# A change to a kernel

A Trainium2 kernel in raw Bass for eight cores. Each change is traced through the code before it is run; then its result is given, and at the end why.

## The inputs

From the reference program:

~~~python
kernel_name = 'mk_decoder_preln_d2_seqx_r8_5d44d4'
~~~

The reference program's inputs, by name, type and shape, before any split over the cores:

~~~text
x: float32 [128, 64, 128]
ctx_1024: float32 [128, 64, 128]
L0_attn_Wq: float32 [128, 128]
L0_attn_Wk: float32 [128, 128]
L0_attn_Wv: float32 [128, 128]
L0_attn_Wo: float32 [128, 128]
L0_xattn_igate_w: float32 [8, 384]
L0_xattn_igate_b: float32 [8]
L0_xattn_fgate_w: float32 [8, 384]
L0_xattn_fgate_b: float32 [8]
L0_xattn_ln_scale: float32 [128]
L0_ffn_gate_w: float32 [8, 128]
L0_ffn_W1: float32 [8, 192, 128]
L0_ffn_W2: float32 [8, 128, 96]
L0_ffn_Ws1: float32 [384, 128]
L0_ffn_Ws2: float32 [128, 192]
L1_attn_ln_gamma: float32 [128]
L1_attn_ln_beta: float32 [128]
L1_attn_Wq: float32 [128, 128]
L1_attn_bq: float32 [128]
L1_attn_Wk: float32 [128, 128]
L1_attn_bk: float32 [128]
L1_attn_Wv: float32 [128, 128]
L1_attn_bv: float32 [128]
L1_attn_Wo: float32 [128, 128]
L1_attn_bo: float32 [128]
L1_xattn_Wq: float32 [128, 128]
L1_xattn_bq: float32 [128]
L1_xattn_Wk: float32 [128, 128]
L1_xattn_bk: float32 [128]
L1_xattn_Wv: float32 [128, 128]
L1_xattn_bv: float32 [128]
L1_xattn_Wo: float32 [128, 128]
L1_xattn_bo: float32 [128]
L1_ffn_wg1: float32 [128, 32]
L1_ffn_bg1: float32 [32]
L1_ffn_wg2: float32 [32, 40]
L1_ffn_bg2: float32 [40]
L1_ffn_We: float32 [20, 128, 128]
L1_ffn_be: float32 [20, 128]
~~~

## The kernel

This version passes the check below. Parts that the changes do not touch are left out, as marked.

~~~python
import concourse.bass as bass
from concourse import mybir
from contextlib import ExitStack
fp32 = mybir.dt.float32
bf16 = mybir.dt.bfloat16
ALU = mybir.AluOpType
ACT = mybir.ActivationFunctionType
AX = mybir.AxisListType
CORES = 8
P = 128
SEQ = 64
BPT = P // SEQ
D = 128
LN_EPS = 1e-5
TG = 2
NB = TG * BPT
TOK = TG * P
WARM_START = 16
def only(n, count):
    return (n,) if 0 <= n < count else ()
class Stage:
    pass
class Bank:
    def __init__(self, ap):
        self.ap, self.left = ap, None
    def claim(self, pe):
        if self.left:
            pe.wait_ge(*self.left)
class Idle:
    def __init__(self, g):
        self.zeros, self.set = g.sb("idle_zeros", [P, P], bf16), g.sem("idle_set")
    def setup_pool(self, pool):
        pool.memset(self.zeros[:, :], 0.0).then_inc(self.set, 1)
    def work(self, pe, bank, count):
        if count:
            bank.claim(pe)
        for _ in range(count):
            pe.matmul(bank.ap, self.zeros[:, :], self.zeros[:, :].unsqueeze(1).to_broadcast([P, 4, P]), start=True, stop=True)
class Tables:
    EXP_LN, SILU, GELU = "natural_log_exp_and_others", "silu_and_others", "gelu_and_others"
# ... lines 41 to 46 left out
class LayerNorm:
    def __init__(self, g, name, tiles, by_pool=(), twice=False):
# ... lines 49 to 57 left out
        self.step, self.root_step = g.sem(name + "_step"), g.sem(name + "_root_step")
# ... lines 59 to 69 left out
    def roots(self, act, first):
        q = slice(first, first + TG)
        while self.rooted in self.by_pool:
            self.rooted += 1
        self.tables.use(act, Tables.EXP_LN)
        act.wait_ge(self.step, 2 * TG * (self.rooted + 1))
        act.activation(self.log[:, 0, q], self.mv[:, q, 1], ACT.Ln, bias=self.eps[:, 0:1]).then_inc(self.root_step, 1)
        if self.twice:
            act.activation(self.log[:, 1, q], self.mv[:, q, 1], ACT.Ln, bias=self.eps[:, 1:2], scale=1.0 + LN_EPS).then_inc(self.root_step, 1)
        act.wait_ge(self.root_step, self.steps_before(self.rooted) + self.roots_of)
        act.activation(self.rstd[:, :, q], self.log[:, :, q], ACT.Exp, scale=-0.5).then_inc(self.root_step, 1)
        self.rooted += 1
    def powers(self, pool, first, call):
        q = slice(first, first + TG)
        v = self.v
        step = self.steps_before(call)
# ... lines 86 to 98 left out
    def scale(self, n):
# ... lines 100 to 102 left out
def linear_attention(g):
    HD = 8
    NH = D // HD
    KVW = D + NH
    EVERY = 2
    NORM, PROJECT, ROPE, SUMS, OUT, WEIGH, FINAL, ADD = 1, 2, 3, 4, 5, 6, 7, 8
    N = g.tiles // TG
# ... lines 110 to 119 left out
    qT = g.sb("la_qT", [D, TOK])
    kvm = g.sb("la_kvm", [D, TG, BPT, KVW])
    den = g.sb("la_den", [P, TG, NH])
    at = g.sb("la_at", [P, TG, D])
# ... lines 124 to 128 left out
    xnT_ps, qT_ps, y_ps = (b.ap[:, 0:TOK] for b in (xnT_b, qT_b, y_b))
    o_ps = o_b.ap[:, 0:TG * KVW].rearrange("p (t n) -> p t n", t=TG)
    (ones_set, xn_done, xnT_ready, xnT_done, qkv_done, rope_ab, rope_sum, v_done, qk_done, kv_sum, kvm_done, qT_ready,
     qT_done, o_done, den_step, at_done, atT_ready, atT_done, y_done, x_new) = (
# ... lines 133 to 137 left out
    s.added = lambda j: EVERY * j + ADD
    def group(t, lag):
        return only((t - lag) // EVERY, N) if (t - lag) % EVERY == 0 else ()
# ... lines 141 to 217 left out
    def act(act, t):
# ... lines 219 to 242 left out
        for j in group(t, ROPE):
# ... lines 244 to 247 left out
            for h in range(BPT):
                r = slice(SEQ * h, SEQ * h + SEQ)
                act.activation(vo[r, :, h, 0:D], qkv_ps[r, :, 2 * D:3 * D], ACT.Copy).then_inc(v_done, 1)
    def pool(pool, t):
        normalise(pool, t, range(BY_DVE, N))
        for j in group(t, ROPE):
# ... lines 254 to 256 left out
            pool.tensor_tensor(av, av, bv[:, :, ::-1], ALU.add).then_inc(rope_sum, 1)
    def dve(dve, t):
        for j in group(t, ADD):
            rows = g.x[:, TG * j:TG * j + TG, :]
            dve.wait_ge(y_done, j + 1)
            dve.tensor_tensor(rows, rows, y_ps.rearrange("p (t d) -> p t d", t=TG), ALU.add).then_inc(x_new, 1)
        for j in group(t, WEIGH):
# ... lines 264 to 266 left out
            dve.tensor_scalar(den[:, :, :], o_ps[:, :, D:KVW], 1e-6, None, ALU.add).then_inc(den_step, 1)
# ... lines 268 to 270 left out
            dve.tensor_tensor(at[:, :, :].rearrange("p t (h e) -> p t h e", h=NH),
                              o_ps[:, :, 0:D].rearrange("p t (h e) -> p t h e", h=NH),
                              den[:, :, :].unsqueeze(3).to_broadcast([P, TG, NH, HD]), ALU.mult).then_inc(at_done, 1)
# ... lines 274 to 277 left out
        for j in group(t, ROPE):
# ... lines 279 to 283 left out
            for to, angles in ((ra, rope_c), (rb, rope_s)):
                dve.tensor_tensor(to[:, :, :], qkv_ps[:, :, 0:2 * D], angles[:, :].unsqueeze(1).to_broadcast([P, TG, 2 * D]),
                                  ALU.mult).then_inc(rope_ab, 1)
        for j in group(t, OUT):
            dve.wait_ge(kv_sum, j + 1)
            if j >= 1:
                dve.wait_ge(o_done, j)
            dve.tensor_tensor(kvm[:, :, :, :], kv_ps, kv_mask[:, :].unsqueeze(1).unsqueeze(1).to_broadcast([D, TG, BPT, KVW]),
                              ALU.mult).then_inc(kvm_done, 1)
# ... lines 293 to 353 stand in the diff
            for h2 in range(2):
# ... lines 355 to 394 stand in the diff
            if j >= 2:
# ... lines 396 to 439 stand in the diff
                act.wait_ge(gates_ready, j)
                act.wait_ge(kE_done, 2 * j)
# ... lines 442 to 486 stand in the diff
            if j == 0:
                pe.wait_ge(casts_done, 2)
                pe.wait_ge(g.mid, 16)
# ... lines 490 to 497 stand in the diff
            f1.claim(pe)
            for k in range(TG):
                mm = pe.transpose(qT_ps[:, P * k:P * k + P], q_tok[:, k, :], g.ident[:, :])
            mm.then_inc(qT_in_ps, 1)
            f1.left = (qT_done, j + 1)
        for j in prepared(t, "k_turn"):
            if j == 0:
                pe.wait_ge(g.ctx_in, 16 * g.CTX_LOADS)
            f1.claim(pe)
            for k in range(NB):
                mm = pe.transpose(kT_ps[:, SEQ * k:SEQ * k + SEQ], g.ctx_rows[0:SEQ, NB * j + k, :], g.ident[0:SEQ, 0:SEQ])
            mm.then_inc(kT_in_ps, 1)
            f1.left = (kT_done, j + 1)
# ... lines 511 to 517 stand in the diff
        dve.wait_ge(den_step, 3 * j + 1)
        dve.tensor_tensor(den[:, :, :], sums, den[:, :, :], ALU.max).then_inc(den_step, 1)
        dve.wait_ge(den_step, 3 * j + 2)
        dve.tensor_scalar(den[:, :, :], den[:, :, :], 1e-6, None, ALU.add).then_inc(den_step, 1)
        dve.wait_ge(den_step, 3 * j + 3)
        dve.reciprocal(den[:, :, :], den[:, :, :]).then_inc(h_done, 1)
        dve.wait_ge(h_done, 2 * j + 1)
# ... lines 525 to 540 stand in the diff
                dve.scalar_tensor_tensor(out=hn[:, k, :], in0=h[:, u, k, :], scalar=ln_h.mean(k), in1=lns[:, :],
                                         op0=ALU.subtract, op1=ALU.mult).then_inc(hn_done, 1)
            for k in range(TG):
                dve.wait_ge(hn_done, TG * j + k + 1)
                op = dve.scalar_tensor_tensor(out=g.x[:, TG * j + k, :], in0=hn[:, k, :], scalar=ln_h.scale(k),
                                              in1=g.x[:, TG * j + k, :], op0=ALU.mult, op1=ALU.add)
            op.then_inc(x_new, 1)
        for j in prepared(t, "stats"):
            dve.wait_ge(*x_ready(j))
            ln.statistics(dve, group_rows(g, j))
# ... lines 551 to 557 stand in the diff
                dve.wait_ge(qT_in_ps, j)
            for k in range(TG):
                n = TG * j + k
# ... lines 561 to 582 stand in the diff
            dve.tensor_tensor(floor[:, :], cs[:, :], cm[:, :], ALU.add).then_inc(gate_step, 1)
    s.pe, s.act, s.pool, s.dve, s.setup_pool = pe, act, pool, dve, setup_pool
    return s
def router(g, name, hidden, x_ready, warm):
    if hidden:
        ROOTS, NORM, TURN, COPY, HIDDEN, GELU, LOGITS, BEST, EXP, SECOND, WEIGHTS = 0, 1, 1, 2, 2, 3, 3, 4, 4, 5, 6
    else:
        ROOTS, NORM, TURN, COPY, LOGITS, BEST, EXP, SECOND, WEIGHTS = 1, 2, 3, 4, 5, 6, 7, 7, 8
    N, EVERY = g.tiles // TG, 4
# ... lines 592 to 594 left out
    E = 20 if hidden else 8
# ... lines 596 to 598 left out
    wgate, first = g.c[name + "_gate"], g.c[name + "_first"]
# ... lines 600 to 612 left out
    f0, f1 = g.front
# ... lines 614 to 616 left out
    xn_done, tr_ready, xT_done, h_ready, h_done, lg_ready, lg_done, top_step, ex_ready, ex_done, rw_done = (
        g.sem(f"{name}_{k}") for k in ("xn_done", "tr_ready", "xT_done", "h_ready", "h_done", "lg_ready", "lg_done",
# ... lines 619 to 623 left out
    steps = [0]
    def group(t, lag):
        return only((t - lag) // EVERY, N) if (t - lag) % EVERY == 0 else ()
# ... lines 627 to 693 left out
    def then(dve, op):
        steps[0] += 1
        op.then_inc(top_step, 1)
        dve.wait_ge(top_step, steps[0])
    def dve_first(dve, t):
        for b in block(t, WEIGHTS):
# ... lines 700 to 703 left out
            dve.tensor_tensor(rw[:, BT * b:BT * b + BT, 0:E], pick[:, 0, :, :], over_experts(den[:, :]),
                              ALU.mult).then_inc(rw_done, 1)
            dve.wait_ge(rw_done, b + 1)
    def dve(dve, t):
# ... lines 708 to 716 left out
        for b in block(t, BEST):
            dve.wait_ge(lg_ready, b + 1)
            if hidden:
                dve.tensor_tensor(lg[:, :, :], lg_ps, bg2.unsqueeze(1).to_broadcast([P, BT, E]), ALU.add).then_inc(lg_done, 1)
# ... lines 721 to 734 left out
    return s
def silu_experts(g, router, x_ready):
    N, E, UNITS = g.tiles // TG, 8, 8
    SILU, HIDDEN, WEIGHT, WEIGH, DOWN, HB = 1, 2, 3, 4, 5, 4
# ... lines 739 to 745 stand in the diff
    xT, rw9 = g.xT["r0"], g.rw["r0"]
    sel = g.sb("se_sel16", [PARTS_END, UNITS, P], bf16)
    rw = g.sb("se_rw", [PARTS_END, 2, TOK], bf16)
    rest = g.sb("se_rest", [E + 1, TOK])
# ... lines 750 to 753 left out
    up_b, b_b, out_b = g.main[0:UP], g.main[3:5], g.main[5]
    f0 = g.front[0]
    rw_ps = f0.ap[0:E + 1, 0:TOK]
    turn_b = lambda k: f0 if k < N - 1 else out_b
    out_ps = out_b.ap[:, 0:TOK]
    (cleared, casts_done, rwT_ready, rw_part, up_ready, b_ready, silu_done, hid_done, hw_done, part_done, yT_done,
     y_ready, x_new) = (g.sem("se_" + k) for k in (
# ... lines 761 to 770 left out
    def group(t, lag):
        return only((t - lag) // UNITS, N) if (t - lag) % UNITS == 0 else ()
    def act(act, t):
        for k in range(3):
            if t == CASTS[k]:
# ... lines 776 to 778 left out
                act.activation(sel[PARTS[k], :, :], sel32, ACT.Copy).then_inc(casts_done, 1)
        for k in group(t, OUT):
# ... lines 781 to 783 left out
            act.activation(yT[:, :], out_ps, ACT.Copy).then_inc(yT_done, 1)
# ... lines 785 to 797 left out
    def pe(pe, t):
        for n in only(t, ALL):
            k, unit = n // UNITS, n % UNITS
            bank = up_b[n % UP]
# ... lines 802 to 820 left out
        for n in only(t - WEIGHT, ALL):
            k, unit = n // UNITS, n % UNITS
            bank = b_b[n % 2]
# ... lines 824 to 871 left out
def softmax_attentions(g, x_ready):
    G, M, HD = 4, 4, 8
    H, W = G * M, M * SEQ
    HB, VW = H // 2, HD + 1
    OWN = g.tiles // TG
# ... lines 877 to 880 left out
    MAX, EXP, TURN, VALUES = 1, 2, 3, 5
    WEIGH, FINAL, ADD = 9, 10, 11
    SCALE = 1.0 / HD ** 0.5
    s = Stage()
    causal = lambda j: j < OWN
# ... lines 886 to 889 left out
    s.added = lambda j: starts[OWN + j] + ADD
    W_ = {n: {k: g.c[f"{n}_{k}"] for k in ("wqk", "wv", "wo", "bo", "cols")} for n in ("sa", "xa")}
# ... lines 892 to 896 left out
    cm = g.sb("at_cm16", [P, SEQ], bf16)
# ... lines 898 to 904 left out
    VBS = 3
    vB = g.sb("at_vB", [P, VBS, NB, HB, 2 * VW])
# ... lines 907 to 910 left out
    at = g.sb("at_at", [P, TG, D])
    atT = g.sb("at_atT", [D, TOK])
    s_b, pT_b, at_b = g.main[0:4], g.main[4], g.main[5]
    f0, f1 = g.front
# ... lines 915 to 928 left out
    before = lambda j: x_ready(j) if causal(j) else (x_new, j - OWN + 1)
    by_row = lambda m: m.rearrange("p (b s) -> p b s", b=NB)
# ... lines 931 to 933 left out
    def group(t, lag):
        return (starts.index(t - lag),) if t - lag in starts else ()
# ... lines 936 to 941 left out
    def setup_pool(pool):
# ... lines 943 to 945 left out
        for half in range(2):
            ones = vB[SEQ * half:SEQ * half + SEQ, :, :, :, VW * half + HD:VW * half + VW]
# ... lines 948 to 984 left out
    def act(act, t):
# ... lines 986 to 992 left out
        for j in other(t, -3):
            act.wait_ge(qk_ready, j + 1)
            act.wait_ge(s_ready, 2 * PPG * (j - 1))
            for k in range(2):
                act.activation(ra[:, j % 2, k, :], f1.ap[:, TOK * k:TOK * k + TOK], ACT.Identity,
                               bias=W_["xa"]["cols"][:, k:k + 1]).then_inc(qk_out, 1)
# ... lines 999 to 1029 left out
    def pe(pe, t):
# ... lines 1031 to 1080 left out
        for j in own(t, -1) + other(t, -4):
            bank = f1 if causal(j) else f0
# ... lines 1083 to 1131 left out
    def rotate(dve, j, part):
        bank, dst, ready, done = ((f1, ra[:, j % 2], qk_ready, qk_out), (f0, rb, qk2_ready, rb_done))[part]
# ... lines 1134 to 1203 left out
def linear_experts(g, router, out_tokens):
    E, C = 20, 4
    CH = E // C
    BY_ACT, BY_DVE = (1, 3), (0, 2, 4)
    N = g.tiles
    EARLY = 3
    PAIR, BIAS, FOLD, ADD = 3, 5, 5, 6
    HURRIED, LAST = N - 2, N - 1
# ... lines 1212 to 1222 left out
    def tile(t, lag=0):
        return only((t - lag) // 2, N) if (t - lag) % 2 == 0 else ()
    def group(t, lag):
        return only((t - lag) // (2 * TG), N // TG) if (t - lag) % (2 * TG) == 0 else ()
# ... lines 1227 to 1248 left out
    def pe(pe, t):
        for n, c in products(t):
            bank = e_b(n, c)
# ... lines 1252 to 1293 left out
    def dve(dve, t):
        for n in tile(t, PAIR):
            p = prod[:, n % 2, :, :]
            if n == HURRIED:
                dve.wait_ge(act_prod, n * 2 + 2)
                dve.wait_ge(dve_prod, n * 3 + 3)
                dve.tensor_tensor(p[:, 4, :], p[:, 3, :], p[:, 4, :], ALU.add).then_inc(pair_done, 1)
            if n == LAST:
                dve.wait_ge(dve_prod, n * 3 + 3)
                dve.tensor_tensor(p[:, 4, :], p[:, 2, :], p[:, 4, :], ALU.add).then_inc(pair_done, 1)
        for n, c in products(t - 1):
            if c in BY_DVE:
# ... lines 1306 to 1310 left out
                dve.tensor_tensor(prod[:, n % 2, c, :].rearrange("p (e d) -> p e d", e=C),
                                  e_b(n, c).ap.rearrange("p (e d) -> p e d", e=C),
                                  rw[:, n, C * c:C * c + C].unsqueeze(2).to_broadcast([P, C, D]), ALU.mult).then_inc(dve_prod, 1)
        for n in tile(t, FOLD):
            q, sum_ = part[:, n % 2, :], acc[:, n % 2, :]
            if n == LAST:
# ... lines 1317 to 1319 left out
                dve.tensor_tensor(p[:, 4, :], p[:, 3, :], p[:, 4, :], ALU.add).then_inc(pair_done, 1)
                dve.wait_ge(pair_done, 3)
            dve.wait_ge(acc_done, n * 4 + 4)
            if n == LAST:
                dve.tensor_tensor(sum_, sum_, p[:, 4, :], ALU.add).then_inc(pair_done, 1)
                dve.wait_ge(pair_done, 4)
            dve.tensor_tensor(q, sum_[:, 0:2 * D], sum_[:, 2 * D:4 * D], ALU.add).then_inc(fold_done, 1)
            dve.wait_ge(fold_done, n * 2 + 1)
            dve.tensor_tensor(q[:, 0:D], q[:, 0:D], q[:, D:2 * D], ALU.add).then_inc(fold_done, 1)
        for n in tile(t, ADD):
# ... lines 1330 to 1332 left out
            dve.tensor_tensor(q[:, 0:D], b_b.ap[:, 0:D], q[:, 0:D], ALU.add).then_inc(part_done, 1)
            dve.wait_ge(part_done, n + 1)
            dve.tensor_tensor(g.x[:, n, :], g.x[:, n, :], q[:, 0:D], ALU.add).then_inc(x_new, 1)
    s.pe, s.act, s.dve, s.pool, s.sync = pe, act, dve, pool, sync
    return s
# ... lines 1338 to 1345 stand in the diff
}
def unpacked(g, tile, keys, shapes):
    at = 0
    for key in keys:
        shape = shapes[key]
# ... lines 1351 to 1360 left out
def decoder_kernel(nc, w, shapes, x_tokens, ctx_tokens, ctx_rows, out_tokens, tiles):
    g = Stage()
    with ExitStack() as held:
        g.tiles = tiles
        g.sb = lambda name, shape, dt=fp32: held.enter_context(nc.sbuf_tensor(name, shape, dt))
        g.sem = lambda name: held.enter_context(nc.semaphore(name))
# ... lines 1367 to 1370 left out
        g.rw = {"r0": g.sb("r0_rw", [P, tiles, 9])}
        g.xT = {"r0": g.sb("r0_xT", [D, tiles * P])}
        g.ident16 = g.sb("ident16", [P, P], bf16)
        g.c = {}
        packs = {n: g.sb("pack_" + n, list(w[n].shape)) for n in PACKS}
        for n, keys in PACKS.items():
            unpacked(g, packs[n], keys, shapes)
        g.ident = g.c["ident"]
        psum = held.enter_context(nc.psum_tensor("psum", [P, 8, 512], fp32))
        banks = [Bank(psum[:, k, :]) for k in range(8)]
        g.main_all, g.main, g.front = psum, banks[0:6], banks[6:8]
        g.x_in = [g.sem(f"x_in{j}") for j in range(tiles // TG)]
        g.first, g.early, g.mid, g.late, g.last = (g.sem(n + "_in") for n in PACKS)
# ... lines 1384 to 1390 stand in the diff
        g.idle = Idle(g)
        g.ln_eps, g.eps_set = g.sb("ln_eps", [P, 2]), g.sem("eps_set")
        r0 = router(g, "r0", False, lambda j: ml.x_ready(j), warm=(0, 0, 4, 4))
        se = silu_experts(g, r0, lambda j: ml.x_ready(j))
        at = softmax_attentions(g, se.x_ready)
# ... lines 1396 to 1403 stand in the diff
        g.rw["r1"] = g.sb("r1_rw", [P, tiles, 20])
        g.xT["r1"] = g.sb("r1_xT", [D, tiles * P])
        r1 = router(g, "r1", True, at.x_ready, warm=(0, 2, 2, 9))
        le = linear_experts(g, r1, out_tokens)
# ... lines 1408 to 1415 stand in the diff
        order = [la, ml, r0, se, at, r1, le]
        late_order = [la, ml, r0, se, at, le, r1]
        ticks = range(-1, start[le] + 2 * tiles + 6)
        with nc.Block() as blk:
            @blk.sync
            def _(sp):
                for j in range(tiles // TG):
# ... lines 1423 to 1430 stand in the diff
                le.sync(sp)
            @blk.scalar
            def _(act):
                act.dma_start(packs["first"][:, :], w["first"]).then_inc(g.first, 16)
# ... lines 1435 to 1442 left out
            def _(pe):
                pe.wait_ge(g.idle.set, 1)
                g.idle.work(pe, g.front[1], WARM_START)
                pe.wait_ge(g.first, 16)
# ... lines 1447 to 1461 left out
            def _(dve):
                dve.wait_ge(g.first, 16)
                dve.tensor_copy(g.ident16[:, :], g.ident).then_inc(ident16_done, 1)
# ... lines 1465 to 1471 left out
def shape_constants():
# ... lines 1473 to 1478 left out
    c = {}
    c["ident"] = np.eye(128, dtype=np.float32)
    c["rope_c"] = np.tile(np.repeat(cos, 2, axis=1), (2, 32))
    s = np.stack([sin, -sin], axis=-1).reshape(64, 8)
    c["rope_s"] = np.tile(s, (2, 32))
# ... lines 1484 to 1502 stand in the diff
    owner = np.where(unit < 768, unit // 96, 8)
    c["se_sel"] = (owner[None, :] == np.arange(9)[:, None]).reshape(9, 8, 128)
    c["at_rope"] = np.stack([np.tile(np.repeat(cos.T, 2, axis=0), (16, 1)),
                             np.tile(np.stack([-sin.T, sin.T], axis=1).reshape(8, 64), (16, 1))], axis=1)
    c["at_causal"] = np.tile(np.where(s <= t, 0.0, -1e30), (2, 1))
    return {k: np.ascontiguousarray(v, dtype=np.float32) for k, v in c.items()}
def laid_out(inputs):
    import numpy as np
    i = inputs
    c = {}
# ... lines 1513 to 1526 stand in the diff
    for k in range(2):
        up[k, 0:768] = w1[:, 96 * k:96 * k + 96].reshape(768, 128)
        up[k, 768:960] = ws1[192 * k:192 * k + 192]
    c["se_w1"] = up.transpose(2, 0, 1).reshape(128, 2, 8, 128)
# ... lines 1531 to 1536 left out
    masks = [feature // 8 % 4 == np.arange(4)[None]]
# ... lines 1538 to 1555 left out
def packed(arrays, keys):
    import numpy as np
    flat = [arrays[k].reshape(arrays[k].shape[0], -1) for k in keys]
    return np.concatenate([np.pad(a, ((0, 128 - a.shape[0]), (0, 0))) for a in flat], axis=1)
def kernel(**inputs):
# ... lines 1561 to 1564 left out
    inputs = {k: _np.asarray(v) for k, v in inputs.items()}
    nc = _bacc.Bacc("TRN2", target_bir_lowering=False, num_devices=1)
    batch = inputs["x"].shape[0] // CORES
    arrays = {**shape_constants(), **laid_out(inputs)}
# ... lines 1569 to 1575 stand in the diff
    aps = {k: nc.dram_tensor(f"in_{k}", v.shape, _mybir.dt.from_np(v.dtype), kind="ExternalInput").ap()
           for k, v in per_core[0].items()}
    out = nc.dram_tensor("out", per_core[0]["x"].shape, _mybir.dt.float32, kind="ExternalOutput").ap()
    decoder_kernel(nc, aps, shapes, aps["x"], aps["ctx"], aps["ctx_rows"], out, batch * SEQ // P)
# ... lines 1580 to 1582 left out
~~~

## The check

Each version is built for the chip and then run in the instruction-level simulator with its race detector on. The run must end, and the outputs must be finite and agree with the reference within bounds. A version can fail by a data race, a semaphore race, a deadlock, NaN or inf, wrong values, a read of memory that it has not written, or a refusal by the build. The simulator fills memory that was never written with NaN and refuses most reads of bytes that still belong to an earlier tile.

## Change 1, to the kernel above

~~~diff
--- before.py
+++ after.py
@@ -293,61 +293,70 @@
     s.pe, s.act, s.pool, s.dve, s.setup_pool = pe, act, pool, dve, setup_pool
     return s
 def mlstm(g, x_ready):
-    N, ROWS = g.tiles // TG, g.tiles * BPT
+    N = g.tiles // TG
     NH, HD = 8, 16
     HP = NH // 2
     VW = HD + 1
-    BANKS = 4
-    IDLE = 2
-    STEPS = dict(stats=9, roots=8, k_turn=8, norm=7, k_copy=7, q_turn=6, q_copy=5, gates=4, masks=4, logs=3, scans=2, args=1,
+    GW = 32
+    STEPS = dict(stats=9, roots=8, k_turn=8, norm=7, k_copy=7, q_turn=6, q_copy=5, gates=4, masks=5, logs=3, scans=2, args=1,
                  floor_turn=1, floor_exp=0, values=0)
     FIRST_STEPS = {**STEPS, **dict(stats=6, roots=6, k_turn=7, norm=5, k_copy=6, q_turn=5, q_copy=4)}
     SECOND_STEPS = {**STEPS, **dict(stats=8)}
-    EXP, WEIGH, VALUES = 1, 2, 3
-    LAST = NB + VALUES
+    EVERY = 4
+    EXP, WEIGH, VALUES, LAST = 1, 1, 2, 4
     s = Stage()
-    wg, gate_b, lns, m_h2, m_pair, keep, restart, m_par, m_hp = (g.c["ml_" + k] for k in (
-        "wg", "gate_b", "scale", "m_h2", "m_pair", "keep", "restart", "m_par", "m_hp"))
+    wg, gate_b, lns, m_h2, m_par, m_hp, ones_h2, ones_hp = (g.c["ml_" + k] for k in (
+        "wg", "gate_b", "scale", "m_h2", "m_par", "m_hp", "ones_h2", "ones_hp"))
     causal32 = g.c["ml_causal"]
-    wgc = g.sb("ml_wgc", [D, 40])
+    wgc = g.sb("ml_wgc", [D, 2, GW])
     causal = g.sb("ml_causal16", [P, SEQ], bf16)
     q_tok = g.sb("ml_q_tok", [P, TG, D])
-    qT = g.sb("ml_qT", [D, TOK])
+    qT = g.sb("ml_qT", [D, 2, TOK])
     kT = g.sb("ml_kT", [D, TOK])
-    qG = g.sb("ml_qG", [D, 2, HP, TOK])
     kE = g.sb("ml_kE", [D, 2, NB, 2, SEQ])
     vB = g.sb("ml_vB", [P, 2, NB, HP, 2, VW])
-    argL, argR = g.argL, g.argR
+    argL, argR = g.sb("ml_argL", [P, 2, 2, SEQ]), g.sb("ml_argR", [P, 2, HP, SEQ])
     fl = g.sb("ml_fl", [P, 2, TG, NH])
     h = g.sb("ml_h", [P, 2, TG, D])
-    f_abs, f_min, cs, gg, cm, floor = (g.sb("ml_" + k, [NH, TOK]) for k in ("f_abs", "f_min", "cs", "gg", "cm", "floor"))
-    dE = g.sb("ml_dE", [P, BANKS, HP, SEQ])
-    cT = g.sb("ml_cT", [P, BANKS, HP, SEQ])
+    ones, zeros = g.sb("ml_ones", [P, SEQ]), g.sb("ml_zeros", [P, SEQ])
+    f_abs, f_min, cs, gg, cm, floor = (g.sb("ml_" + k, [P, SEQ]) for k in ("f_abs", "f_min", "cs", "gg", "cm", "floor"))
+    dE = g.sb("ml_dE", [P, NB, HP, SEQ])
+    cT = g.sb("ml_cT", [P, NB, HP, SEQ])
     den = g.sb("ml_den", [P, TG, NH])
     hn = g.sb("ml_hn", [P, TG, D])
     ln, ln_h = LayerNorm(g, "ml_ln", g.tiles), LayerNorm(g, "ml_lnh", TG, by_pool=[N - 1])
-    row_b, out_b = g.main[0:BANKS], g.main[4:6]
+    row_b, out_b = g.main[0:NB], g.main[4:6]
     f0, f1 = g.front
     s_ps = [b.ap[:, 0:HP * SEQ].rearrange("p (h s) -> p h s", h=HP) for b in row_b]
     e_ps = [b.ap[:, HP * SEQ:2 * HP * SEQ].rearrange("p (h s) -> p h s", h=HP) for b in row_b]
+    s_tile = [g.main_all[:, BPT * k:BPT * k + BPT, 0:HP * SEQ] for k in range(TG)]
+    e_tile = [g.main_all[:, BPT * k:BPT * k + BPT, HP * SEQ:2 * HP * SEQ] for k in range(TG)]
     out_ps = [b.ap[:, 0:NH * VW] for b in out_b]
-    kT_ps, gate_ps, qT_ps = f1.ap[:, 0:TOK], f0.ap[:, 0:TOK], f1.ap[:, 0:TOK]
+    kT_ps, qT_ps = f1.ap[:, 0:TOK], f1.ap[:, 0:TOK]
+    f_ps, i_ps = f0.ap[:, 0:SEQ], f0.ap[:, SEQ:2 * SEQ]
     fl_ps = f0.ap[:, 0:TG * NH].rearrange("p (t h) -> p t h", t=TG)
-    (vB_set, casts_done, q_done, qT_in_ps, kT_in_ps, qT_done, qG_done, kT_done, kE_done, vB_done, gates_ready, f_step,
+    (consts_set, vB_set, casts_done, q_done, qT_in_ps, kT_in_ps, qT_done, kT_done, kE_done, vB_done, gates_ready, f_step,
      gate_step, argL_done, argR_done, scores_ready, exps_done, c_done, fl_ready, fl_done, pv_done, den_step, h_done, hn_done, x_new) = (
         g.sem("ml_" + k) for k in (
-            "vB_set", "casts_done", "q_done", "qT_in_ps", "kT_in_ps", "qT_done", "qG_done", "kT_done", "kE_done", "vB_done",
+            "consts_set", "vB_set", "casts_done", "q_done", "qT_in_ps", "kT_in_ps", "qT_done", "kT_done", "kE_done", "vB_done",
             "gates_ready", "f_step", "gate_step", "argL_done", "argR_done", "scores_ready", "exps_done", "c_done", "fl_ready", "fl_done",
             "pv_done", "den_step", "h_done", "hn_done", "x_new"))
     VB_SET = 1 + 4
     s.x_ready = lambda j: (x_new, j + 1)
     s.prep = FIRST_STEPS["stats"]
+    s.added = lambda j: EVERY * j + LAST + 2
     by_row = lambda m: m.rearrange("p (b t) -> p b t", b=NB)
     def prepared(t, step):
         steps = lambda j: FIRST_STEPS if j == 0 else SECOND_STEPS if j == 1 else STEPS
-        return [j for j in range(N) if t == NB * j - steps(j)[step]]
+        return [j for j in range(N) if t == EVERY * j - steps(j)[step]]
+    def group(t, lag):
+        return only((t - lag) // EVERY, N) if (t - lag) % EVERY == 0 else ()
+    def tile(t, lag):
+        return [(j, k) for k in range(TG) for j in group(t, lag + k)]
     def setup_pool(pool):
         ln_h.setup_pool(pool)
+        pool.memset(ones[:, :], 1.0).then_inc(consts_set, 1)
+        pool.memset(zeros[:, :], 0.0).then_inc(consts_set, 1)
         pool.memset(vB[:, :, :, :, :, :], 0.0).then_inc(vB_set, 1)
         pool.wait_ge(vB_set, 1)
         for u in range(2):
@@ -355,40 +364,40 @@
                 pool.memset(vB[SEQ * h2:SEQ * h2 + SEQ, u, :, :, h2, HD:VW], 1.0).then_inc(vB_set, 1)
         pool.wait_ge(vB_set, VB_SET)
     def pool(pool, t):
-        if t == LAST + 1 + NB * (N - 1):
+        if t == EVERY * (N - 1) + LAST + 1:
             ln_h.powers(pool, 0, N - 1)
+        for j in prepared(t, "args"):
+            if j >= 2:
+                pool.wait_ge(scores_ready, j - 1)
+            pool.wait_ge(gate_step, j * 6 + 4)
+            pool.tensor_tensor(argL[:, j % 2, :, :], gg[:, :].unsqueeze(1).to_broadcast([P, 2, SEQ]),
+                               m_par[:, :].unsqueeze(2).to_broadcast([P, 2, SEQ]), ALU.mult).then_inc(argL_done, 1)
+            pool.wait_ge(gate_step, j * 6 + 5)
+            pool.tensor_tensor(argR[:, j % 2, :, :], cm[:, :].unsqueeze(1).to_broadcast([P, HP, SEQ]),
+                               m_hp[:, :].unsqueeze(2).to_broadcast([P, HP, SEQ]), ALU.mult).then_inc(argR_done, 1)
+            pool.wait_ge(argR_done, j + 1)
+        for j in prepared(t, "masks"):
+            pool.wait_ge(kT_done, j + 1)
+            if j == 0:
+                pool.wait_ge(g.mid, 16)
+            if j >= 2:
+                pool.wait_ge(scores_ready, j - 1)
+            for h2 in range(2):
+                pool.tensor_tensor(kE[:, j % 2, :, h2, :], by_row(kT[:, :]), m_h2[:, h2:h2 + 1].unsqueeze(2).to_broadcast([D, NB, SEQ]),
+                                   ALU.mult).then_inc(kE_done, 1)
+            pool.wait_ge(kE_done, 2 * j + 2)
         for j in prepared(t, "values"):
             if j == 0:
                 pool.wait_ge(vB_set, VB_SET)
                 pool.wait_ge(g.ctx_in, 16 * g.CTX_LOADS)
             if j >= 2:
-                pool.wait_ge(pv_done, NB * (j - 1))
+                pool.wait_ge(pv_done, TG * (j - 1))
             for h2 in range(2):
                 r = slice(SEQ * h2, SEQ * h2 + SEQ)
                 pool.tensor_copy(vB[r, j % 2, :, :, h2, 0:HD],
                                  g.ctx_rows[r, NB * j:NB * j + NB, :].rearrange("p b (hp two e) -> p b hp two e", two=2, e=HD)
                                  [:, :, :, h2, :]).then_inc(vB_done, 1)
                 pool.wait_ge(vB_done, 2 * j + h2 + 1)
-        for j in prepared(t, "args"):
-            pool.wait_ge(gate_step, j * 6 + 5)
-            pool.wait_ge(qG_done, HP * (j + 1))
-            if j == 0:
-                pool.wait_ge(g.args_in, 16 * g.ARG_LOADS)
-            if j >= 2:
-                pool.wait_ge(scores_ready, NB * (j - 1))
-            for hp in range(HP):
-                pool.tensor_tensor(argR[32:40, j % 2, :, hp, :], by_row(cm[:, :]),
-                                   m_hp[0:8, hp:hp + 1].unsqueeze(2).to_broadcast([8, NB, SEQ]), ALU.mult).then_inc(argR_done, 1)
-            pool.wait_ge(argR_done, HP * (j + 1))
-        for j in prepared(t, "masks"):
-            pool.wait_ge(qT_done, j + 1)
-            if j == 0:
-                pool.wait_ge(g.mid, 16)
-            if j >= 2:
-                pool.wait_ge(scores_ready, NB * (j - 1))
-            for hp in range(HP):
-                pool.tensor_tensor(qG[:, j % 2, hp, :], qT[:, :], m_pair[:, hp:hp + 1].to_broadcast([D, TOK]),
-                                   ALU.mult).then_inc(qG_done, 1)
     def act(act, t):
         for j in prepared(t, "floor_exp"):
             act.wait_ge(fl_ready, j + 1)
@@ -396,44 +405,29 @@
                 act.wait_ge(h_done, 2 * (j - 1))
             g.tables.use(act, Tables.EXP_LN)
             act.activation(fl[:, j % 2, :, :], fl_ps, ACT.Exp, scale=-1.0).then_inc(fl_done, 1)
-        for r in only(t - EXP, ROWS):
+        for j, k in tile(t, EXP):
             g.tables.use(act, Tables.EXP_LN)
-            act.wait_ge(scores_ready, r + 1)
-            if r >= BANKS:
-                act.wait_ge(c_done, r - BANKS + 1)
-            act.activation(dE[:, r % BANKS, :, :], e_ps[r % BANKS], ACT.Exp).then_inc(exps_done, 1)
-        for j in prepared(t, "args"):
+            act.wait_ge(scores_ready, j + 1)
+            if j >= 1:
+                act.wait_ge(c_done, TG * (j - 1) + k + 1)
+            act.activation(dE[:, BPT * k:BPT * k + BPT, :, :].rearrange("p b h s -> p b (h s)"), e_tile[k], ACT.Exp).then_inc(exps_done, 1)
+        for j in prepared(t, "logs"):
             if j == 0:
-                act.wait_ge(g.args_in, 16 * g.ARG_LOADS)
-            act.wait_ge(gate_step, j * 6 + 5)
-            if j >= 2:
-                act.wait_ge(scores_ready, NB * (j - 1))
-            for h2 in range(2):
-                act.activation(argL[0:8, j % 2, :, h2, :], by_row(gg[:, :]), ACT.Copy,
-                               scale=m_par[0:8, h2:h2 + 1]).then_inc(argL_done, 1)
-        for j in prepared(t, "logs"):
+                act.wait_ge(g.mid, 16)
             act.wait_ge(gates_ready, j + 1)
             if j >= 1:
                 act.wait_ge(gate_step, j * 6 - 4)
             g.tables.use(act, Tables.EXP_LN)
-            act.activation(f_abs[:, :], gate_ps[32:40, :], ACT.Abs, bias=gate_b[32:40, 1:2]).then_inc(f_step, 1)
+            act.activation(f_abs[:, :], f_ps, ACT.Abs, bias=gate_b[:, 1:2]).then_inc(f_step, 1)
             act.wait_ge(f_step, j * 3 + 1)
             act.activation(f_abs[:, :], f_abs[:, :], ACT.Exp, scale=-1.0).then_inc(f_step, 1)
             act.wait_ge(f_step, j * 3 + 2)
             act.activation(f_abs[:, :], f_abs[:, :], ACT.Ln, bias=1.0).then_inc(f_step, 1)
-        for j in prepared(t, "masks"):
-            if j == 0:
-                act.wait_ge(g.mid, 16)
-            act.wait_ge(kT_done, j + 1)
-            if j >= 2:
-                act.wait_ge(scores_ready, NB * (j - 1))
-            for h2 in range(2):
-                act.activation(kE[:, j % 2, :, h2, :], by_row(kT[:, :]), ACT.Copy, scale=m_h2[:, h2:h2 + 1]).then_inc(kE_done, 1)
         for j in prepared(t, "q_copy"):
             act.wait_ge(qT_in_ps, j + 1)
-            if j >= 1:
-                act.wait_ge(qG_done, j * HP)
-            act.activation(qT[:, :], qT_ps, ACT.Copy).then_inc(qT_done, 1)
+            if j >= 2:
+                act.wait_ge(scores_ready, j - 1)
+            act.activation(qT[:, j % 2, :], qT_ps, ACT.Copy).then_inc(qT_done, 1)
         for j in prepared(t, "k_copy"):
             act.wait_ge(kT_in_ps, j + 1)
             if j >= 1:
@@ -442,45 +436,61 @@
             act.activation(kT[:, :], kT_ps, ACT.Copy).then_inc(kT_done, 1)
         for j in prepared(t, "roots"):
             ln.roots(act, TG * j)
-        for j in only((t - LAST - 1) // NB, N - 1) if (t - LAST - 1) % NB == 0 else ():
-            ln_h.roots(act, 0)
+        for j in group(t, LAST + 1):
+            if j < N - 1:
+                ln_h.roots(act, 0)
     def pe(pe, t):
-        for r in only(t, ROWS):
-            j, u, b, bank = r // NB, r // NB % 2, r % NB, row_b[r % BANKS]
-            if r == 0:
-                g.idle.work(pe, bank, 8)
-            if b == 0:
-                pe.wait_ge(qG_done, HP * j + HP)
-                pe.wait_ge(kE_done, 2 * j + 2)
-                pe.wait_ge(argL_done, 2 * j + 2)
-                pe.wait_ge(argR_done, HP * j + HP)
-            g.idle.work(pe, bank, IDLE)
-            pe.matmul(s_ps[r % BANKS], kE[:, u, b, :, :], qG[:, u, :, SEQ * b:SEQ * b + SEQ], start=True, stop=True)
-            pe.matmul(e_ps[r % BANKS], argL[:, u, b, :, :], argR[:, u, b, :, :], start=True, stop=False)
-            pe.matmul(e_ps[r % BANKS], g.ident16[:, :], causal[:, :].unsqueeze(1).to_broadcast([P, HP, SEQ]),
-                      start=False, stop=True).then_inc(scores_ready, 1)
-            bank.left = (c_done, r + 1)
-        for r in only(t - VALUES, ROWS):
-            j, u, b, n = r // NB, r // NB % 2, r % NB, r // BPT
-            q = slice(SEQ * (r % BPT), SEQ * (r % BPT) + SEQ)
-            if r % BPT == 0:
-                g.idle.work(pe, out_b[n % 2], 3 if r >= ROWS - BPT else 0)
-            pe.wait_ge(c_done, r + 1)
-            if b == 0:
+        for j in group(t, 0):
+            u = j % 2
+            g.idle.work(pe, row_b[0], 8 if j == 0 else 3)
+            pe.wait_ge(kE_done, 2 * j + 2)
+            pe.wait_ge(qT_done, j + 1)
+            for b in range(NB):
+                row_b[b].claim(pe)
+            for step in range(NB):
+                for hp in range(HP):
+                    b, f = (hp + step) % NB, slice(2 * HD * hp, 2 * HD * hp + 2 * HD)
+                    pe.matmul(s_ps[b][:, hp, :], kE[f, u, b, :, :], qT[f, u, SEQ * b:SEQ * b + SEQ],
+                              start=True, stop=True, tile_position=(2 * HD * hp, 0), skip_group_check=True)
+            for b in range(NB):
+                pe.matmul(e_ps[b], g.ident16[:, :], causal[:, :].unsqueeze(1).to_broadcast([P, HP, SEQ]),
+                          start=True, stop=False, skip_group_check=True)
+            pe.wait_ge(argL_done, j + 1)
+            for b in range(NB):
+                r = slice(GW * b, GW * b + GW)
+                pe.matmul(e_ps[b], argL[r, u, :, :], ones_hp[r, :, :], start=False, stop=False,
+                          tile_position=(GW * b, 0), skip_group_check=True)
+            pe.wait_ge(argR_done, j + 1)
+            for b in range(NB):
+                r = slice(GW * b, GW * b + GW)
+                mm = pe.matmul(e_ps[b], ones_h2[r, :, :], argR[r, u, :, :], start=False, stop=True,
+                               tile_position=(GW * b, 0), skip_group_check=True)
+            mm.then_inc(scores_ready, 1)
+            for b in range(NB):
+                row_b[b].left = (c_done, TG * j + b // BPT + 1)
+        for j, k in tile(t, VALUES):
+            u = j % 2
+            g.idle.work(pe, out_b[k], 3)
+            pe.wait_ge(c_done, TG * j + k + 1)
+            if k == 0:
                 pe.wait_ge(vB_done, 2 * j + 2)
-            if r % BPT == 0:
-                out_b[n % 2].claim(pe)
+            out_b[k].claim(pe)
             for hp in range(HP):
-                mm = pe.matmul(out_ps[n % 2][q, 2 * VW * hp:2 * VW * hp + 2 * VW], cT[:, r % BANKS, hp, :],
-                               vB[:, u, b, hp, :, :], start=True, stop=True)
+                for i in range(BPT):
+                    b = BPT * k + i
+                    mm = pe.matmul(out_ps[k][SEQ * i:SEQ * i + SEQ, 2 * VW * hp:2 * VW * hp + 2 * VW], cT[:, b, hp, :],
+                                   vB[:, u, b, hp, :, :], start=True, stop=True, tile_position=(0, SEQ * i))
             mm.then_inc(pv_done, 1)
-            out_b[n % 2].left = (h_done, 2 * j + 2)
+            out_b[k].left = (h_done, 2 * j + 2)
         for j in prepared(t, "floor_turn"):
             g.idle.work(pe, f0, 6 if j == 0 else 0)
             pe.wait_ge(gate_step, j * 6 + 6)
             f0.claim(pe)
             for k in range(TG):
-                mm = pe.transpose(fl_ps[:, k, :], floor[:, P * k:P * k + P], g.ident[0:NH, 0:NH])
+                for i in range(BPT):
+                    b = BPT * k + i
+                    mm = pe.matmul(fl_ps[SEQ * i:SEQ * i + SEQ, k, :], floor[:, :], g.ident[:, GW * b:GW * b + NH],
+                                   start=True, stop=True, tile_position=(0, SEQ * i))
             mm.then_inc(fl_ready, 1)
             f0.left = (fl_done, j + 1)
         for j in prepared(t, "gates"):
@@ -490,8 +500,14 @@
             pe.wait_ge(qT_done, j + 1)
             pe.wait_ge(kT_done, j + 1)
             f0.claim(pe)
-            pe.matmul(gate_ps[0:40, :], wg[:, 0, :], qT[:, :], start=True, stop=False)
-            pe.matmul(gate_ps[0:40, :], wgc[:, :], kT[:, :], start=False, stop=True).then_inc(gates_ready, 1)
+            for gate, to in ((1, f_ps), (0, i_ps)):
+                for b in range(NB):
+                    pe.matmul(to[GW * b:GW * b + GW, :], wg[:, 0, gate, :], qT[:, j % 2, SEQ * b:SEQ * b + SEQ], start=True, stop=False,
+                              tile_position=(0, GW * b), skip_group_check=True)
+                for b in range(NB):
+                    mm = pe.matmul(to[GW * b:GW * b + GW, :], wgc[:, gate, :], kT[:, SEQ * b:SEQ * b + SEQ], start=False, stop=True,
+                                   tile_position=(0, GW * b), skip_group_check=True)
+            mm.then_inc(gates_ready, 1)
             f0.left = (gate_step, j * 6 + 4)
         for j in prepared(t, "q_turn"):
             pe.wait_ge(q_done, TG * j + TG)
@@ -511,7 +527,7 @@
     def normalise(dve, j):
         o = g.main_all[:, 4:6, 0:NH * VW].rearrange("p t (h v) -> p t h v", v=VW)
         sums = o[:, :, :, HD]
-        dve.wait_ge(pv_done, NB * j + NB)
+        dve.wait_ge(pv_done, TG * j + TG)
         dve.wait_ge(fl_done, j + 1)
         dve.scalar_tensor_tensor(out=den[:, :, :], in0=sums, scalar=-1.0, in1=fl[:, j % 2, :, :],
                                  op0=ALU.mult, op1=ALU.max).then_inc(den_step, 1)
@@ -525,16 +541,17 @@
         dve.tensor_tensor(h[:, j % 2, :, :].rearrange("p t (h e) -> p t h e", h=NH), o[:, :, :, 0:HD],
                           den[:, :, :].unsqueeze(3).to_broadcast([P, TG, NH, HD]), ALU.mult).then_inc(h_done, 1)
     def dve(dve, t):
-        for r in only(t - WEIGH, ROWS):
-            dve.wait_ge(exps_done, r + 1)
-            if r >= BANKS:
-                dve.wait_ge(pv_done, r - BANKS + 1)
-            dve.tensor_tensor(cT[:, r % BANKS, :, :], s_ps[r % BANKS], dE[:, r % BANKS, :, :], ALU.mult).then_inc(c_done, 1)
-        for j in only((t - LAST) // NB, N) if (t - LAST) % NB == 0 else ():
+        for j, k in tile(t, WEIGH):
+            dve.wait_ge(exps_done, TG * j + k + 1)
+            if j >= 1:
+                dve.wait_ge(pv_done, TG * (j - 1) + k + 1)
+            dve.tensor_tensor(cT[:, BPT * k:BPT * k + BPT, :, :].rearrange("p b h s -> p b (h s)"), s_tile[k],
+                              dE[:, BPT * k:BPT * k + BPT, :, :].rearrange("p b h s -> p b (h s)"), ALU.mult).then_inc(c_done, 1)
+        for j in group(t, LAST):
             normalise(dve, j)
             dve.wait_ge(h_done, 2 * j + 2)
             ln_h.statistics(dve, [(k, h[:, j % 2, k, :]) for k in range(TG)])
-        for j in only((t - LAST - 2) // NB, N) if (t - LAST - 2) % NB == 0 else ():
+        for j in group(t, LAST + 2):
             u = j % 2
             ln_h.wait_roots(dve, j)
             for k in range(TG):
@@ -551,7 +568,7 @@
             if j == 0:
                 dve.wait_ge(g.mid, 16)
                 dve.tensor_copy(causal[:, :], causal32[:, :]).then_inc(casts_done, 1)
-                dve.tensor_tensor(wgc[:, :], wg[:, 1, :], wg[:, 2, :], ALU.add).then_inc(casts_done, 1)
+                dve.tensor_tensor(wgc[:, :, :], wg[:, 1, :, :], wg[:, 2, :, :], ALU.add).then_inc(casts_done, 1)
         for j in prepared(t, "norm"):
             ln.wait_roots(dve, j)
             if j >= 1:
@@ -561,22 +578,24 @@
                 dve.tensor_scalar(q_tok[:, k, :], g.x[:, n, :], ln.mean(n), ln.scale(n),
                                   ALU.subtract, ALU.mult).then_inc(q_done, 1)
         for j in prepared(t, "scans"):
+            if j == 0:
+                dve.wait_ge(consts_set, 2)
             dve.wait_ge(f_step, j * 3 + 1)
-            dve.tensor_scalar(f_min[:, :], gate_ps[32:40, :], gate_b[32:40, 1:2], 0.0,
-                              ALU.add, ALU.min).then_inc(gate_step, 1)
+            dve.tensor_scalar(f_min[:, :], f_ps, gate_b[:, 1:2], 0.0, ALU.add, ALU.min).then_inc(gate_step, 1)
             dve.wait_ge(f_step, j * 3 + 3)
             dve.wait_ge(gate_step, j * 6 + 1)
             dve.tensor_tensor(f_min[:, :], f_min[:, :], f_abs[:, :], ALU.subtract).then_inc(gate_step, 1)
             dve.wait_ge(gate_step, j * 6 + 2)
-            dve.tensor_tensor_scan(cs[:, :], keep[0:NH, 0:TOK], f_min[:, :], 0.0, ALU.mult, ALU.add).then_inc(gate_step, 1)
-            if j >= 1:
-                dve.wait_ge(argL_done, j * 2)
-                dve.wait_ge(argR_done, HP * j)
+            dve.tensor_tensor_scan(cs[:, :], ones[:, :], f_min[:, :], 0.0, ALU.mult, ALU.add).then_inc(gate_step, 1)
+            if j >= 1:
+                dve.wait_ge(argL_done, j)
             dve.wait_ge(gate_step, j * 6 + 3)
-            dve.scalar_tensor_tensor(out=gg[:, :], in0=gate_ps[0:8, :], scalar=gate_b[0:8, 0:1], in1=cs[:, :],
+            dve.scalar_tensor_tensor(out=gg[:, :], in0=i_ps, scalar=gate_b[:, 0:1], in1=cs[:, :],
                                      op0=ALU.add, op1=ALU.subtract).then_inc(gate_step, 1)
+            if j >= 1:
+                dve.wait_ge(argR_done, j)
             dve.wait_ge(gate_step, j * 6 + 4)
-            dve.tensor_tensor_scan(cm[:, :], restart[0:NH, 0:TOK], gg[:, :], -1e30, ALU.add, ALU.max).then_inc(gate_step, 1)
+            dve.tensor_tensor_scan(cm[:, :], zeros[:, :], gg[:, :], -1e30, ALU.add, ALU.max).then_inc(gate_step, 1)
             if j >= 1:
                 dve.wait_ge(fl_ready, j)
             dve.wait_ge(gate_step, j * 6 + 5)
@@ -739,7 +758,7 @@
     OUT = UNITS + DOWN
     PARTS = [slice(32 * k, 32 * k + E + 1) for k in range(3)]
     PARTS_END = PARTS[2].stop
-    CASTS = (-24, -22, -20)
+    CASTS = (-21, -19, -17)
     UP = 3
     s = Stage()
     w1, w2, sel32 = g.c["se_w1"], g.c["se_w2"], g.c["se_sel"]
@@ -1338,8 +1357,8 @@
 PACKS = {
     "first": ("ident", "la_wqkv"),
     "early": ("rope_c", "rope_s", "kv_mask", "la_wo"),
-    "mid": ("ml_wg", "ml_gate_b", "ml_scale", "ml_m_h2", "ml_m_pair", "ml_keep", "ml_restart", "ml_m_par", "ml_m_hp",
-            "ml_causal", "r0_gate", "r0_first"),
+    "mid": ("ml_wg", "ml_gate_b", "ml_scale", "ml_m_h2", "ml_m_par", "ml_m_hp", "ml_ones_h2", "ml_ones_hp", "ml_causal",
+            "r0_gate", "r0_first"),
     "late": ("se_w1", "se_w2", "se_sel", "at_rope", "at_causal") + tuple(
         f"{n}_{k}" for n in ("sa", "xa") for k in ("wqk", "wv", "wo", "bo", "cols")),
     "last": ("r1_gate", "r1_first", "r1_wg1", "r1_bg1", "r1_bg2", "le_we", "le_be"),
@@ -1384,7 +1403,6 @@
         g.EARLY = 1
         g.ctx_in, g.CTX_LOADS = g.sem("ctx_in"), 1
         g.tokens_in = g.sem("tokens_in")
-        g.args_in, g.ARG_LOADS = g.sem("args_in"), 2
         g.stored = g.sem("stored")
         ident16_done = g.sem("ident16_done")
         g.tables = Tables()
@@ -1396,8 +1414,6 @@
         whole = g.sb
         with ExitStack() as shared:
             g.sb = lambda name, shape, dt=fp32: shared.enter_context(nc.sbuf_tensor(name, shape, dt))
-            g.argL = g.sb("ml_argL", [40, 2, NB, 2, SEQ])
-            g.argR = g.sb("ml_argR", [40, 2, NB, 4, SEQ])
             la = linear_attention(g)
             ml = mlstm(g, la.x_ready)
         g.sb = whole
@@ -1408,8 +1424,8 @@
         start, at_tick = {}, 0
         start[la] = 0
         start[ml] = start[la] + la.added(0) + ml.prep
-        start[r0] = start[ml] + 9
-        start[se] = start[ml] + 18
+        start[r0] = start[ml] + ml.added(0)
+        start[se] = start[r0] + 9
         start[at] = start[se] + 34
         start[r1] = start[at] + at.added(0)
         start[le] = start[at] + at.ticks
@@ -1423,8 +1439,6 @@
                     sp.dma_start(g.x[:, TG * j:TG * j + TG, :], x_tokens[:, TG * j:TG * j + TG, :]).then_inc(g.x_in[j], 16)
                 sp.dma_start(packs["mid"][:, :], w["mid"]).then_inc(g.mid, 16)
                 sp.dma_start(g.ctx_rows[:, :, :], ctx_rows).then_inc(g.ctx_in, 16)
-                sp.dma_start(g.argL[:, :, :, :, :], w["argL"]).then_inc(g.args_in, 16)
-                sp.dma_start(g.argR[:, :, :, :, :], w["argR"]).then_inc(g.args_in, 16)
                 sp.dma_start(packs["late"][:, :], w["late"]).then_inc(g.late, 16)
                 sp.dma_start(g.ctx_tokens[:, :, :], ctx_tokens).then_inc(g.tokens_in, 16)
                 sp.dma_start(packs["last"][:, :], w["last"]).then_inc(g.last, 16)
@@ -1484,19 +1498,15 @@
     head = np.arange(128) // 8
     same = (head[:, None] == head[None, :]).astype(np.float32)
     c["kv_mask"] = np.concatenate([same, (head[:, None] == np.arange(16)[None]).astype(np.float32)], axis=1)
-    p, h8 = np.arange(128), np.arange(8)
-    c["ml_m_h2"] = (p[:, None] // 16 % 2 == np.arange(2)[None])
-    c["ml_m_pair"] = (p[:, None] // 32 == np.arange(4)[None]) / 16 ** 0.5
-    first = np.arange(TOK) % 64 == 0
-    c["ml_keep"] = np.tile(1.0 - first, (8, 1))
-    c["ml_restart"] = np.tile(-1e30 * first, (8, 1))
-    c["ml_m_par"] = (h8[:, None] % 2 == np.arange(2)[None])
-    c["ml_m_hp"] = -1.0 * (h8[:, None] // 2 == np.arange(4)[None])
+    p = np.arange(128)
+    c["ml_m_h2"] = (p[:, None] // 16 % 2 == np.arange(2)[None]) / 16 ** 0.5
+    head = np.where(p % 32 < 8, p % 32, -9)
+    own_half, own_pair = head[:, None] % 2 == np.arange(2)[None], head[:, None] // 2 == np.arange(4)[None]
+    c["ml_m_par"], c["ml_m_hp"] = own_half & (head >= 0)[:, None], -1.0 * own_pair
+    c["ml_ones_h2"] = np.repeat(c["ml_m_par"][:, :, None], 64, axis=2)
+    c["ml_ones_hp"] = np.repeat(own_pair[:, :, None], 64, axis=2)
     t, s = np.arange(64)[:, None], np.arange(64)[None]
     c["ml_causal"] = np.tile(np.where(t <= s, 0.0, -1e30), (2, 1))
-    c["argL"], c["argR"] = np.zeros((40, 2, NB, 2, 64)), np.zeros((40, 2, NB, 4, 64))
-    c["argL"][32:40] = (h8[:, None] % 2 == np.arange(2)[None])[:, None, None, :, None]
-    c["argR"][0:8] = (h8[:, None] // 2 == np.arange(4)[None])[:, None, None, :, None]
     for name, tiles, experts in (("r0_first", TG, 8), ("r1_first", TG, 20)):
         c[name] = np.broadcast_to(np.arange(experts) > 0, (128, tiles, experts))
     unit = np.arange(1024)
@@ -1513,14 +1523,13 @@
     c["la_wqkv"] = np.concatenate([i["L0_attn_Wq"], i["L0_attn_Wk"], i["L0_attn_Wv"]], axis=1)
     c["la_wo"] = i["L0_attn_Wo"]
     f32 = np.float32
-    wg = np.zeros((128, 3, 40), f32)
-    wg[:, :, 0:8] = i["L0_xattn_igate_w"].reshape(8, 3, 128).transpose(2, 1, 0)
-    wg[:, :, 32:40] = i["L0_xattn_fgate_w"].reshape(8, 3, 128).transpose(2, 1, 0)
+    wg = np.zeros((128, 3, 2, 32), f32)
+    gb = np.zeros((4, 32, 2), f32)
+    for k, name in enumerate(("igate", "fgate")):
+        wg[:, :, k, 0:8] = i[f"L0_xattn_{name}_w"].reshape(8, 3, 128).transpose(2, 1, 0)
+        gb[:, 0:8, k] = i[f"L0_xattn_{name}_b"]
     c["ml_wg"] = wg
-    gb = np.zeros((40, 2), f32)
-    gb[0:8, 0] = i["L0_xattn_igate_b"]
-    gb[32:40, 1] = i["L0_xattn_fgate_b"]
-    c["ml_gate_b"] = gb
+    c["ml_gate_b"] = gb.reshape(128, 2)
     c["ml_scale"] = np.tile(i["L0_xattn_ln_scale"], (128, 1))
     w1, ws1 = i["L0_ffn_W1"], i["L0_ffn_Ws1"]
     up = np.zeros((2, 1024, 128), f32)
@@ -1569,7 +1578,7 @@
     shapes = {k: v.shape for k, v in arrays.items()}
     by_partition = lambda m: _np.ascontiguousarray(m.reshape(-1, P, m.shape[-1]).transpose(1, 0, 2))
     rows_twice = lambda m: _np.ascontiguousarray(_np.tile(m.transpose(1, 0, 2), (BPT, 1, 1)))
-    shared = {"argL": arrays["argL"], "argR": arrays["argR"], **{n: packed(arrays, keys) for n, keys in PACKS.items()}}
+    shared = {n: packed(arrays, keys) for n, keys in PACKS.items()}
     own = lambda m, c: m[batch * c:batch * (c + 1)]
     per_core = [{"x": by_partition(own(inputs["x"], c)), "ctx": by_partition(own(inputs["ctx_1024"], c)),
                  "ctx_rows": rows_twice(own(inputs["ctx_1024"], c)), **shared} for c in range(CORES)]
~~~

### Trace

**Step 1. Inventory, in diff order.**
- `mlstm` header: EVERY=4, WEIGH 1, VALUES 2, LAST 4, `masks` from 4 to 5. `qT` is doubled, `qG` goes, gate tensors become [P, 64], `argL`/`argR` become local, `ones`/`zeros` and the semaphore `consts_set` are new.
- Pool: `args` builds both arguments; `masks` builds `kE`. `qG` work is gone.
- ACT: exps run per tile over two banks; `argL` and `kE` work is gone; `logs` gains a wait on `g.mid`.
- PE: scores per group in row tiles; values, floors and gates in column tiles.
- DVE: weighing per tile, scans over 64 columns, new waits.
- `CASTS`, `PACKS`, `args_in`, `start[r0]`, `start[se]`, the constants and the `wg`/`gate_b` layouts change.

**Step 2. Do the new masks give the same numbers?** `head` is p%32 for the first eight rows of each 32, else -9. `own_half` would be true for -9 on half 1, but `& (head >= 0)` removes it; -9//2 = -5 matches no pair. `argL` times `ones_hp` sums gg[h,s] over h%2==h2 and h//2==hp, which is one head. `ones_h2` times `argR` gives -cm[h,t] for that same head. The factor 1/4 moved from `m_pair` to `m_h2`, while the gates still read unscaled `qT` and `kT`. The arithmetic agrees.

**Step 3. Padding rows.** Rows 8..31 of each group feed K=128 floor matmuls, so they must be finite. `wg` and `gb` start as `np.zeros`, hence f_ps=0, f_abs=ln 2, cs=-0.69(t+1), gg=-cs, cm its running maximum, floor near 0. The gate matmuls have M=32 at partitions 0, 32, 64, 96, so every row is written. No NaN enters.

**Step 4. Scans.** `ones*state + f_min` from 0 is the cumulative sum; `max(zeros+state, gg)` from -1e30 is the running maximum. Each partition now holds one sequence, so the restart inputs are not needed. `dve.wait_ge(consts_set, 2)` meets exactly two Pool increments. At j=1, `argL_done>=1` precedes overwriting `gg` and `argR_done>=1` precedes overwriting `cm`; one increment per group makes those counts right. `cs` is last read by the floor op, increment 6j, and the next scan waits for 6j+2.

**Step 5. PSUM bits in the gates bank.** For f, four start matmuls cover quadrants 0..3 at columns 0..63, then four accumulating ones. The i group starts afterwards at columns 64..127 and clears the bits, but f is complete and its data stays. Within i no further start comes. ACT reads f_ps first; DVE waits `f_step 3j+1` before touching f0. The next user claims gate_step 6j+4, after the last read, of i_ps.

**Step 6. Score banks.** Each `s_ps` matmul is a closed group; the causal `start=True` clears bits later, not data. Then `argL`, then `argR`, both `start=False`, accumulate on columns 256..511, all 128 partitions. Bank b gets row tile b for both, so no two row tiles meet there. The single increment on the last matmul is sound: the Trainium skill's TensorE page says matmuls end in program order.

**Step 7. Different row tiles in one bank during scores.** Step 0 sends hp 0..3 to banks 0..3; step 1 sends hp0 to bank 1, where hp1 wrote three matmuls earlier. The Trainium skill's PSUM page says different row tiles may not write one bank × quadrant together. Row tile 0 must finish its own bank-0 matmul first, which began only about one issue before hp1's. A small overlap on silicon cannot be excluded: nothing but spacing separates them. All are PE instructions in one queue, with disjoint columns, so whether a detector of unordered accesses objects is uncertain. It remains the main risk.

**Step 8. Reuse across groups, j=0, 2, 3.**
- Group 2 `kE` slot 0 waits `scores_ready>=1`, the end of group 0; `qT`, `argL`, `argR` wait likewise.
- `vB` slot 0 waits `pv_done>=2`, both tiles of group 0.
- `dE` tile k of group 3 waits `c_done>=4+k+1`, the same tile of group 2.
- `cT` tile k waits `pv_done>=4+k+1`.
- Banks 0,1 are released at `c_done 2j+1` and 2,3 at `2j+2`; weighing follows the exps of that tile, so ACT and DVE do not meet in a bank.
- `kT` is rewritten after `gates_ready>=j` and `kE_done>=2j`, still two per group.

**Step 9. Loads.** `m_h2` and `m_par` on Pool follow its `g.mid` wait in `masks`, tick -5, before `args`, tick -1. ACT's bias read has its own new wait in `logs`. PE waits `g.mid` in `gates`, before `ones_hp`. `gate_b` on DVE follows the cast block's wait. No printed line still uses `h8`, `args_in` or `w["argL"]`.

**Step 10. Deadlock by ticks.** Group j on PE, tick 4j, needs masks (4j-5), q_copy (at most 4j-4) and args (4j-1). Args need scans (4j-2), logs (4j-3) and gates (4j-4). Next gates at 4j need `fl_done j+1`, issued by ACT at 4j after floor_turn at 4j-1. Values at 4j+2, 4j+3 precede normalise at 4j+4. No edge points backward.

**Step 11. Shifted stages.** r0 now starts at ml+6, phase 2 instead of 1. Its turn falls on phase 1, its logits on phase 3. Even if logits sit in f0 behind floor_turn, they wait only for ACT's floor_exp one tick later, which needs nothing later from PE. The router's bank lines are left out. `se` starts at ml+15; casts stay at ml-6, since 15-21 equals 18-24. With four groups, the last weighing is at tick 14 and normalise at 16, while `se` reaches `main[3]` and `main[4]` from 18; claims would cover it anyhow.

**Step 12. Operands and space.** Row tiles start at 0/32/64/96 on both operands; column tiles match output partitions. Pool touches SBUF only. DVE takes one PSUM tensor per op. The removed `qG`, the larger arguments and keep/restart exceed all additions, so space falls. `wg` becomes four-dimensional, as `se_w1` already is in a pack.

**Step 13. Weighing.** No certain fault was found. The riskiest new access is the row-tiled writing of `s_ps[b][:, hp, :]`; rotation by `(hp + step) % NB` and in-order matmuls separate the writes, with little margin. Its reading by DVE is closed by `dve.wait_ge(exps_done, TG * j + k + 1)`. The forecast is a pass, with a bank conflict as the leading alternative.

Verdict before the run: it passes the check (chance of passing: 77 in 100).

### Result

The version failed with a data race.

~~~text
PsumBankConflict: PSUM bank conflict (core 0): PE WRITE(psum) and the earlier PE WRITE(psum) both use PSUM bank 1, partitions 0-31, and nothing orders them: the earlier instruction is PE instruction #158 and engine PE is only synchronized with PE instructions through #132. PSUM collision: two Tensor Engine matmuls from different row tiles (stationary operands at SBUF partitions 32 and 0, tiling mode 32x128) write the same PSUM bank quadrant (partitions 0-127 and 0-127) without ordering. The PE array runs different row tiles of one tiling mode concurrently; on trn2 this is NRT error 1004 (PSUM_COLLISION) at 4 or more fp32 columns per matmul and silently wrong sums at 1-2 columns.
Prior Instruction I-1166 :  PE Matmult out=[dt.float32@psum_set+576:[[4096, 128], [1, 64]]] in=[dt.float32@ml_qT_set+16448:[[512, 32], [1, 64]], dt.float32@ml_kE_set+32896:[[1024, 32], [1, 128]]] start_tensor_calc=True stop_tensor_calc=True tile_size=(32, 128) tile_position=(32, 0) 
Current Instruction I-1169 :  PE Matmult out=[dt.float32@psum_set+512:[[4096, 128], [1, 64]]] in=[dt.float32@ml_qT_set+64:[[512, 32], [1, 64]], dt.float32@ml_kE_set+128:[[1024, 32], [1, 128]]] start_tensor_calc=True stop_tensor_calc=True tile_size=(32, 128) tile_position=(0, 0) 
~~~

## Trying a fix

Step 7 found it: I-1166 is hp 1 of step 0 (row tile 32), I-1169 hp 0 of step 1 (row tile 0), both in bank 1. Spacing orders nothing, so PE must wait after each step, also the last, before `argL`'s row tiles.

~~~diff
--- before.py
+++ after.py
@@ -343,4 +343,5 @@
             "pv_done", "den_step", "h_done", "hn_done", "x_new"))
     VB_SET = 1 + 4
+    step_scored = g.sem("ml_step_scored")
     s.x_ready = lambda j: (x_new, j + 1)
     s.prep = FIRST_STEPS["stats"]
@@ -451,6 +452,8 @@
                 for hp in range(HP):
                     b, f = (hp + step) % NB, slice(2 * HD * hp, 2 * HD * hp + 2 * HD)
-                    pe.matmul(s_ps[b][:, hp, :], kE[f, u, b, :, :], qT[f, u, SEQ * b:SEQ * b + SEQ],
-                              start=True, stop=True, tile_position=(2 * HD * hp, 0), skip_group_check=True)
+                    mm = pe.matmul(s_ps[b][:, hp, :], kE[f, u, b, :, :], qT[f, u, SEQ * b:SEQ * b + SEQ],
+                                   start=True, stop=True, tile_position=(2 * HD * hp, 0), skip_group_check=True)
+                mm.then_inc(step_scored, 1)
+                pe.wait_ge(step_scored, NB * j + step + 1)
             for b in range(NB):
                 pe.matmul(e_ps[b], g.ident16[:, :], causal[:, :].unsqueeze(1).to_broadcast([P, HP, SEQ]),
~~~

Within a step the four row tiles use four banks, and matmuls end in order, so the wait on the last one orders each bank's next row tile. `NB * j + step + 1` matches one increment per step and only looks back, so it cannot deadlock. One semaphore is added where `qG_done` and `args_in` went. The risk left is a fault further on, since the run stopped early: the bank's other tiling modes, or a wait in the shifted stages. Chance of passing: 77 in 100.

The patched version passed the check.

The run confirms that a completion wait on PE after each score step ends the reported conflict; the patched version was not run on a chip. It cures the fault and keeps the row tiles, but gives up overlap between steps: each wait covers the whole step, though bank 1 needed only hp 1 before hp 0. No run tested the wait after the last step alone, so its need is not proven.

## Why change 1 failed

The rule that decides is in the message and on the Trainium skill's PSUM page: different row tiles of one tiling mode may not write one bank × quadrant at once, and software must order them. Disjoint columns do not help.

Before the change, full-height matmuls of `kE[:, u, b, :, :]` against masked `qG` wrote these banks, without row tiles.

A chip is exposed too: the PSUM page gives error 1004, as measured, at 4 or more fp32 columns per matmul, and these have 64. Whether this exact spacing overlaps was not run.

The trace in hindsight. Step 7 found the exact pair and the rule, then let it go: "All are PE instructions in one queue, with disjoint columns, so whether a detector of unordered accesses objects is uncertain." Neither ground helps. The PSUM page counts collisions by bank × quadrant and puts the ordering on software. The TensorE page gives about 4 ns between starts of concurrent row tiles, and ordered completion does not stop overlap.

Step 13 repeated the error by calling in-order matmuls a separation; no wait stood inside the loop. The patched version uses that completion order soundly, because PE waits for the increment on a step's last matmul before it goes on. Step 6's "no two row tiles meet there" holds only for the `argL`/`argR` matmuls; the same banks also take scores from all four row tiles.

To carry over. When full-height matmuls become row-tiled ones, list the PSUM bank of each `tile_position` row: if two row tiles of one tiling mode write the same bank × quadrant with no ordering between them, treat it as a collision, whatever the columns, queue order or rotation.
